# A change to a kernel

A Trainium2 kernel in raw Bass. Each change is traced through the code before it is run; then its result is given, and at the end why.

## The inputs

The reference program's inputs, by name, type and shape:

~~~text
x: float32 [8, 128, 256]
fside_S2_0: float32 [128]
ctx_2048: float32 [8, 128, 256]
L0_attn_Wq: float32 [256, 256]
L0_attn_bq: float32 [256]
L0_attn_Bq: float32 [16, 256]
L0_attn_Aq: float32 [256, 16]
L0_attn_Wk: float32 [256, 256]
L0_attn_bk: float32 [256]
L0_attn_Bk: float32 [16, 256]
L0_attn_Ak: float32 [256, 16]
L0_attn_Wv: float32 [256, 256]
L0_attn_bv: float32 [256]
L0_attn_Bv: float32 [16, 256]
L0_attn_Av: float32 [256, 16]
L0_attn_Wo: float32 [256, 256]
L0_attn_bo: float32 [256]
L0_attn_Bo: float32 [16, 256]
L0_attn_Ao: float32 [256, 16]
L0_xattn_k: float32 [16, 256]
L0_ffn_wg: float32 [256, 8]
L0_ffn_w1: float32 [8, 128, 256]
L0_ffn_w2: float32 [8, 256, 128]
~~~

## The kernel

This version passes the check below. Parts that the changes do not touch are left out, as marked.

~~~python
from contextlib import ExitStack
import concourse.bass as bass
from concourse import mybir
F32 = mybir.dt.float32
F32R = mybir.dt.float32r
I32 = mybir.dt.int32
ALU = mybir.AluOpType
ACT = mybir.ActivationFunctionType
AX = mybir.AxisListType
B = 8
S = 128
D = 256
C = D // 128
HEADS, HD = 16, 16
GROUPS = 4
GH = HEADS // GROUPS
RANK = 16
LORA = 8.0 / RANK
SCALE = HD ** -0.5
NH = 16
CH = S // NH
E, TOP, HID = 8, 4, 128
EPS = 1e-5
NEWTON = 3
NEWTON_OPS = 1 + 4 * NEWTON
MATS = 4
Q, K, V, O = range(MATS)
HALVES = 2
HB = B // HALVES
CONV_BUFS = 4
TOEP_SLOTS = CONV_BUFS
EXPERT_BUFS = 4
HID_BUFS = 4
WARM = 13
AHEAD = 2
FFN_W = C * E * HID + E * D
W_PARTS = 8
W_PART = FFN_W // W_PARTS
IDENT, BLOCK, HMASK, TRI, CONSTS = 0, 128, 256, 264, 328
def program(nc, x, xT, ctx_rows, ctx_cols, WT, loraB, loraA, bqk, bvo, skip_bias, toep, ffnT, wgT, consts, out):
    with ExitStack() as stack:
        def sb(name, shape, dt=F32):
            return stack.enter_context(nc.sbuf_tensor(name, shape, dt))
        def sem(name):
            return stack.enter_context(nc.semaphore(name))
# ... lines 46 to 60 left out
        wg_sb = sb("wg_sb", [128, C, E])
        const_sb = sb("const_sb", [128, CONSTS])
        ident = const_sb[:, IDENT:IDENT + 128]
# ... lines 64 to 81 left out
        x2 = x_sb
        stats = sb("stats", [S, HB, 6])
        moments = sb("moments", [S, HB, 2])
        nw_v = sb("nw_v", [S, HB])
        nw_h = sb("nw_h", [S, HB])
        nw_a = sb("nw_a", [S, HB])
        rstd = sb("rstd", [S, HB])
        minus_half = sb("minus_half", [S, HB])
        three_halves = sb("three_halves", [S, HB])
        vT = sb("vT", [128, B, C, S])
        skip_ctx = sb("skip_ctx", [S, B, D])
        gated = direct = skip_ctx
        z = sb("z", [128, 2, HB * C * CH * CH])
        mixT = vT
        x2T = kM[:, 0].rearrange("p c e w s -> p c (e w s)")
        x2T_hi = sb("x2T_hi", [128, C, B * S], F32R)
        x2T_lo = sb("x2T_lo", [128, C, B * S], F32R)
        gateT = sb("gateT", [E, B * S])
        gate = sb("gate", [S, B, E])
        above = sb("above", [S, B, E * E])
        ties = sb("ties", [S, B, E * E])
        rank = sb("rank", [S, B, E])
        chosen = sb("chosen", [S, B, E])
        top = sb("top", [S, B])
        soft = sb("soft", [S, B, E])
        total = sb("total", [S, B])
        weight = sb("weight", [S, B, E])
# ... lines 109 to 112 left out
        bank = [stack.enter_context(nc.psum_tensor(f"bank{i}", [128, 512], F32)) for i in range(8)]
        ps_scores, ps_turned = bank[0:2], bank[2:4]
        ps_attn, ps_qk, ps_v, ps_o = bank[4], bank[5], bank[6], bank[7]
        ps_lora = bank[4:8]
        ps_conv, ps_turn = bank[0:4], bank[6:8]
        ps_hidden, ps_expert = bank[4:6], bank[0:4]
        ld_w, ld_lora, ld_small, ld_const = [sem("ld_wqk"), sem("ld_wvo")], sem("ld_lora"), sem("ld_small"), sem("ld_const")
        ld_x, ld_ctx, ld_wg, ld_ffn = sem("ld_x"), sem("ld_ctx"), sem("ld_wg"), sem("ld_ffn")
        ld_xT = [sem("ld_xT0"), sem("ld_xT1")]
        ld_toep = [sem(f"ld_toep{i}") for i in range(TOEP_SLOTS)]
        stored = sem("stored")
        lora_done, w_ready, cleared, xb_ready = sem("lora_done"), sem("w_ready"), sem("cleared"), sem("xb_ready")
        warm_ready = sem("warm_ready")
        qk_done, v_done, qk_ready, v_ready, kM_ready = (
            sem("qk_done"), sem("v_done"), sem("qk_ready"), sem("v_ready"), sem("kM_ready"))
        scores_done, max_ready, shifted_ready, probs_ready, turned_done, probsT_ready = (
            sem("scores_done"), sem("max_ready"), sem("shifted_ready"), sem("probs_ready"), sem("turned_done"),
            sem("probsT_ready"))
        pv_done, inv_ready, attnT_ready, o_done = sem("pv_done"), sem("inv_ready"), sem("attnT_ready"), sem("o_done")
        x1_summed, x1_ready = sem("x1_summed"), sem("x1_ready")
        guessed, newton = sem("guessed"), sem("newton")
        vT_done, vT_ready, gated_ready, blocks_done, direct_ready, base_ready = (
            sem("vT_done"), sem("vT_ready"), sem("gated_ready"), sem("blocks_done"), sem("direct_ready"),
            sem("base_ready"))
        kv_ready, conv_done, z_ready, mixT_ready = sem("kv_ready"), sem("conv_done"), sem("z_ready"), sem("mixT_ready")
        mix_done, x2_summed, x2_ready = sem("mix_done"), sem("x2_summed"), sem("x2_ready")
        x2T_done, x2T_ready, gateT_done, gateT_ready, gate_done, gating, gate_exp = (
            sem("x2T_done"), sem("x2T_ready"), sem("gateT_done"), sem("gateT_ready"), sem("gate_done"),
            sem("gating"), sem("gate_exp"))
# ... lines 142 to 145 left out
        def half(n):
            return slice(HB * n, HB * n + HB)
        def w1(t, c, e):
            return t[:, c * E * HID + e * HID:c * E * HID + (e + 1) * HID]
        def w2(t, e):
            return t[:, C * E * HID + e * D:C * E * HID + (e + 1) * D]
        block = stack.enter_context(nc.Block())
        @block.sync
        def _(sp):
# ... lines 155 to 163 left out
            for u in range(TOEP_SLOTS):
                sp.dma_start(toep_sb[:, u], toep[u]).then_inc(ld_toep[u], 16)
            sp.dma_start(wg_sb[:], wgT).then_inc(ld_wg, 16)
            sp.dma_start(ffn_sb[:], ffnT[:, 0:FFN_W // 2]).then_inc(ld_ffn, 16)
            with sp.Fori(2, B - 1, 2) as i:
# ... lines 169 to 186 left out
        def _(act):
# ... lines 188 to 207 left out
            def vT_out(b):
                act.wait_ge(vT_done, b + 1)
                nc.scalar.copy(vT[:, bass.ds(b, 1)].rearrange("p o c s -> p (o c s)"), ps_v[:, D:2 * D]
                               ).then_inc(vT_ready, 1)
            def weights_hi(part, second):
                nc.scalar.copy(ffn_hi[:, bass.ds(W_PART * part, W_PART)],
                               ffn_sb[:, bass.ds(W_PART * (part - W_PARTS // 2 * second), W_PART)]).then_inc(w_hi_ready, 1)
            def step(b, slot, before=2, last=False, part=None):
                for g in range(GROUPS):
                    G = GROUPS * b + g
                    exp(G, g % 2, before == 0 and g < 2)
                    if g == 0 and not last:
                        if before:
                            act.wait_ge(scores_done, GROUPS * b)
                            act.wait_ge(kM_ready, 4 * b)
                        qk_out(b + 1, 1 - slot)
                    if g == GROUPS - 1 and before == 2:
                        vT_out(b - 2)
                    turned_out(G, g % 2, before == 0 and g < 2)
                    if g == 2 and part is not None:
                        weights_hi(part, 0)
            act.wait_ge(warm_ready, 1)
            nc.scalar.activation(warmed[:], warm[:, 0:1], ACT.Exp)
            act.wait_ge(ld_small, 48)
            qk_out(0, 0)
            step(0, 0, before=0)
            act.wait_ge(ld_ctx, 32)
            nc.scalar.activation(skip_ctx[:].rearrange("p b d -> p (b d)"), ctx_r[:].rearrange("p b d -> p (b d)"),
                                 ACT.Copy, scale=skip_sb[:, 0:1]).then_inc(skip_ready, 1)
            step(1, 1, before=1)
            act.wait_ge(ld_ffn, 16)
            with act.Fori(2, B - 3, 2) as i:
                step(i, 0, part=i - 2)
# ... lines 241 to 243 left out
            vT_out(B - 2)
            act.wait_ge(ld_ffn, 32)
            weights_hi(W_PARTS // 2, 1)
            vT_out(B - 1)
            for part in range(W_PARTS // 2 + 1, W_PARTS):
                weights_hi(part, 1)
            def x2T_out(n):
                for q in range(2):
                    pair = 2 * n + q
                    act.wait_ge(x2T_done, pair + 1)
                    for t in (x2T, x2T_hi):
                        nc.scalar.copy(t[:].rearrange("p c (b s) -> p c b s", b=B)[:, :, 2 * pair:2 * pair + 2, :],
                                       ps_turn[q][:].rearrange("p (b c s) -> p c b s", b=2, c=C)).then_inc(x2T_ready, 1)
            def gateT_out(n):
                act.wait_ge(gateT_done, n + 1)
                nc.scalar.copy(gateT[:, n * 512:(n + 1) * 512], ps_turn[0][0:E, :]).then_inc(gateT_ready, 1)
            def gate_exponent(n):
                act.wait_ge(gating, GATING_OPS * n + GATE_SHIFTED)
                nc.scalar.activation(soft[:, half(n)], soft[:, half(n)], ACT.Exp).then_inc(gate_exp, 1)
            def relu(k, e, first=False):
                act.wait_ge(h_done, k + 1)
                if not first:
                    act.wait_ge(h_split, k - HID_BUFS + 1)
                    act.wait_ge(expert_done, k - HID_BUFS + 1)
                for t in (hT, hT_hi):
                    nc.scalar.activation(t[:, e % HID_BUFS], ps_hidden[e % 2][:, 0:2 * S], ACT.Relu).then_inc(h_ready, 1)
            x2T_out(0)
            for e in range(E):
                relu(e, e, e < HID_BUFS)
                if e == 0:
                    gateT_out(0)
                if e == 1:
                    gate_exponent(0)
                if e == 6:
                    x2T_out(1)
                if e == 7:
                    gateT_out(1)
                    gate_exponent(1)
            with act.Fori(1, B // 2) as p:
                for e in range(E):
                    relu(E * p + e, e)
        @block.gpsimd
        def _(pool):
            nc.gpsimd.memset(ones[:], 0.0).then_inc(cleared, 1)
            nc.gpsimd.memset(vz[:], 0.0).then_inc(cleared, 1)
            nc.gpsimd.memset(minus_half[:], -0.5).then_inc(cleared, 1)
            nc.gpsimd.memset(three_halves[:], 1.5).then_inc(cleared, 1)
            pool.wait_ge(cleared, 1)
            nc.gpsimd.memset(ones[:, 0, 0:HD], 1.0).then_inc(cleared, 1)
            nc.gpsimd.memset(ones[:, 1, HD:2 * HD], 1.0).then_inc(cleared, 1)
            def mask_keys(b, slot):
                for c in range(C):
                    pool.wait_ge(qk_ready, 4 * b + 2 * c + 2)
                    for e in range(2):
                        nc.gpsimd.tensor_tensor(
                            kM[:, slot, c, e], kT[:, slot, c].unsqueeze(1).to_broadcast([128, GH, S]),
                            head_mask[:, e].unsqueeze(2).to_broadcast([128, GH, S]), ALU.mult).then_inc(kM_ready, 1)
            def inverse_root(call, n, steps=range(NEWTON)):
                done = NEWTON_OPS * call
                v, hv, a, y = nw_v[:, 0:n], nw_h[:, 0:n], nw_a[:, 0:n], rstd[:, 0:n]
                if 0 in steps:
                    pool.wait_ge(guessed, call + 1)
                    nc.gpsimd.tensor_tensor(hv, v, minus_half[:, 0:n], ALU.mult).then_inc(newton, 1)
                for k in steps:
                    at = done + 1 + 4 * k
                    pool.wait_ge(newton, at)
                    nc.gpsimd.tensor_tensor(a, y, y, ALU.mult).then_inc(newton, 1)
                    pool.wait_ge(newton, at + 1)
                    nc.gpsimd.tensor_tensor(a, a, hv, ALU.mult).then_inc(newton, 1)
                    pool.wait_ge(newton, at + 2)
                    nc.gpsimd.tensor_tensor(a, a, three_halves[:, 0:n], ALU.add).then_inc(newton, 1)
                    pool.wait_ge(newton, at + 3)
                    nc.gpsimd.tensor_tensor(y, y, a, ALU.mult).then_inc(newton, 1)
            def base(b, slot):
                pool.wait_ge(direct_ready, b + 1)
                row = x1[:, bass.ds(b, 1), :].rearrange("p o d -> p (o d)")
                nc.gpsimd.tensor_tensor(row, x1_now[:, slot], direct[:, bass.ds(b, 1), :].rearrange("p o d -> p (o d)"),
                                        ALU.add).then_inc(base_ready, 1)
            def products(n, h, slot, first=False):
                k = NH * n + h
                if not first:
                    pool.wait_ge(conv_done, k - CONV_BUFS + 1)
                shape = [128, HB * C, CH, CH]
                at = lambda t: t[:, half(n), :, bass.ds(CH * h, CH)].rearrange("p b c i -> p (b c) i")
                nc.gpsimd.tensor_tensor(
                    kv[:, slot].rearrange("p (m i j) -> p m i j", i=CH, j=CH), at(vT).unsqueeze(3).to_broadcast(shape),
                    at(ctx_c).unsqueeze(2).to_broadcast(shape), ALU.mult).then_inc(kv_ready, 1)
            pool.wait_ge(ld_const, 16)
            mask_keys(0, 0)
            mask_keys(1, 1)
            def with_bias(b):
                one = x_sb[:, bass.ds(b, 1), :].rearrange("p o d -> p (o d)")
                nc.gpsimd.tensor_tensor(one, one, bvo_sb[:, 1], ALU.add).then_inc(xb_ready, 1)
            def gate_direct(b, slot):
                pool.wait_ge(x1_ready, b + 1)
                nc.gpsimd.tensor_tensor(gated[:, bass.ds(b, 1), :].rearrange("p o d -> p (o d)"), x1_now[:, slot],
                                        skip_ctx[:, bass.ds(b, 1), :].rearrange("p o d -> p (o d)"), ALU.mult
                                        ).then_inc(gated_ready, 1)
            def weights_lo(part, second):
                pool.wait_ge(w_hi_ready, part + 1)
                cut = bass.ds(W_PART * part, W_PART)
                whole = ffn_sb[:, bass.ds(W_PART * (part - W_PARTS // 2 * second), W_PART)]
                nc.gpsimd.tensor_tensor(ffn_lo[:, cut], whole, ffn_hi[:, cut].bitcast(F32), ALU.subtract
                                        ).then_inc(w_lo_ready, 1)
            pool.wait_ge(ld_x, 16)
            pool.wait_ge(ld_small, 48)
            with_bias(0)
            pool.wait_ge(cleared, 6)
            def step(b, slot, before=2, last=False, part=None):
                if not last:
                    pool.wait_ge(scores_done, GROUPS * b)
                    mask_keys(b + 1, 1 - slot)
                with_bias(b)
                if before == 2:
                    gate_direct(b - 2, slot)
                inverse_root(b - 1, 1)
                if part is not None:
                    weights_lo(part, 0)
                if before == 2:
                    base(b - 2, slot)
            step(1, 1, before=1)
            pool.wait_ge(skip_ready, 1)
            with pool.Fori(2, B - 3, 2) as i:
                step(i, 0, part=i - 2)
                step(i + 1, 1, part=i - 1)
            step(B - 2, 0)
            pool.wait_ge(ld_ctx, 32)
            pool.wait_ge(vT_ready, HB)
            products(0, 0, 0, True)
            products(0, 1, 1, True)
# ... lines 374 to 383 left out
            base(B - 1, 1)
            products(0, 7, 3)
            with pool.Fori(8, NH - 3, CONV_BUFS) as i:
                for u in range(CONV_BUFS):
                    products(0, i + u, u)
            pool.wait_ge(vT_ready, B)
            with pool.Fori(0, NH - 7, CONV_BUFS) as i:
                for u in range(CONV_BUFS):
                    products(1, i + u, u)
            inverse_root(B, HB)
            for u in range(CONV_BUFS):
                products(1, NH - CONV_BUFS + u, u)
            for part in range(W_PARTS // 2, W_PARTS):
                weights_lo(part, 1)
            def split_x2T(pair):
                pool.wait_ge(x2T_ready, 2 * pair + 2)
                at = lambda t: t[:, :, 2 * S * pair:2 * S * (pair + 1)]
                nc.gpsimd.tensor_tensor(at(x2T_lo), at(x2T), at(x2T_hi).bitcast(F32), ALU.subtract).then_inc(x2T_split, 1)
            def split_hidden(k, e, first=False):
                pool.wait_ge(h_ready, 2 * k + 2)
                if not first:
                    pool.wait_ge(expert_done, k - HID_BUFS + 1)
                u = e % HID_BUFS
                nc.gpsimd.tensor_tensor(hT_lo[:, u], hT[:, u], hT_hi[:, u].bitcast(F32), ALU.subtract).then_inc(h_split, 1)
            split_x2T(0)
            split_x2T(1)
            for e in range(E):
                split_hidden(e, e, e < HID_BUFS)
                if e == 1:
                    inverse_root(B + 1, HB)
                if e == 6:
                    split_x2T(2)
                    split_x2T(3)
            with pool.Fori(1, B // 2) as p:
                for e in range(E):
                    split_hidden(E * p + e, e)
# ... lines 420 to 423 left out
        def _(dve):
            def row(t, b):
                return t[:, bass.ds(b, 1), :].rearrange("p o d -> p (o d)")
            def statistics(rows):
                n = len(rows)
                dve.drain()
                for u, r in enumerate(rows):
                    nc.vector.bn_stats(stats[:, u], r)
                dve.drain()
                for u in range(n):
                    nc.vector.bn_aggr(moments[:, u], stats[:, u])
                dve.drain()
                v, y = nw_v[:, 0:n], rstd[:, 0:n]
                nc.vector.tensor_scalar(v, moments[:, 0:n, 1], EPS, None, ALU.add)
                dve.drain()
                nc.vector.tensor_scalar(y.bitcast(I32), v.bitcast(I32), -0.5, float(0x5F3759DF), ALU.mult,
                                        ALU.add).then_inc(guessed, 1)
            def layernorm(call, rows, outs, ready):
                dve.wait_ge(newton, NEWTON_OPS * (call + 1))
                for u, (r, o) in enumerate(zip(rows, outs)):
                    nc.vector.tensor_scalar(o, r, moments[:, u, 0:1], rstd[:, u:u + 1], ALU.subtract,
                                            ALU.mult).then_inc(ready, 1)
            nc.vector.memset(warm[:], 0.0).then_inc(warm_ready, 1)
            for m in range(MATS):
# ... lines 448 to 452 left out
            def v_out(b, slot):
                dve.wait_ge(v_done, b + 1)
                for e in range(2):
                    cut = lambda t: t.rearrange("p (c w e d) -> p c w e d", c=C, w=GH, e=2)[:, :, :, e, :]
                    nc.vector.tensor_tensor(vz[:, slot, :, e, :, HD * e:HD * (e + 1)], cut(ps_v[:, 0:D]),
                                            cut(bvo_sb[:, 0]), ALU.add).then_inc(v_ready, 1)
            def shift(G, par, first=False):
# ... lines 460 to 465 left out
                nc.vector.tensor_tensor(shifted[:, par].rearrange("p (h k) -> p h k", h=GH), scores,
                                        rowmax[:, par].unsqueeze(2).to_broadcast([S, GH, S]),
                                        ALU.subtract).then_inc(shifted_ready, 1)
            def normalise(b):
                dve.wait_ge(pv_done, GROUPS * b + GROUPS)
                nc.vector.reciprocal(inv_sum[:].rearrange("p c s -> p (c s)"), ps_attn[:, D:2 * D]).then_inc(inv_ready, 1)
                dve.wait_ge(inv_ready, b + 1)
                nc.vector.tensor_tensor(attnT[:].rearrange("p c s -> p (c s)"), ps_attn[:, 0:D],
                                        inv_sum[:].rearrange("p c s -> p (c s)"), ALU.mult).then_inc(attnT_ready, 1)
            def residual(b):
                dve.wait_ge(o_done, b + 1)
                nc.vector.tensor_tensor(row(x1, b), ps_o[:, 0:D], row(x_sb, b), ALU.add).then_inc(x1_summed, 1)
                statistics([row(x1, b)])
            def direct_out(b):
                dve.wait_ge(blocks_done, b + 1)
                nc.vector.tensor_tensor(row(direct, b), ps_o[:, D:2 * D], row(ctx_r, b), ALU.mult
                                        ).then_inc(direct_ready, 1)
            def step(b, slot, before=2, last=False):
                G = GROUPS * b
                shift(G, 0, before == 0)
                shift(G + 1, 1, before == 0)
                if before:
                    normalise(b - 1)
                shift(G + 2, 0)
                if not last:
                    v_out(b + 1, 1 - slot)
                if before == 2:
                    layernorm(b - 2, [row(x1, b - 2)], [x1_now[:, slot]], x1_ready)
                shift(G + 3, 1)
                if before:
                    dve.wait_ge(xb_ready, b)
                    residual(b - 1)
                if before == 2:
                    direct_out(b - 2)
            dve.wait_ge(ld_small, 48)
            dve.wait_ge(cleared, 6)
            v_out(0, 0)
            step(0, 0, before=0)
            step(1, 1, before=1)
            dve.wait_ge(ld_ctx, 32)
            with dve.Fori(2, B - 3, 2) as i:
                step(i, 0)
# ... lines 508 to 510 left out
            def query(n, h, k, par, first=False):
                dve.wait_ge(conv_done, k + 1)
                if not first:
                    dve.wait_ge(mixT_ready, k - 1)
                nc.vector.tensor_tensor(
                    z[:, par % 2].rearrange("p (m i j) -> p m i j", i=CH, j=CH),
                    ps_conv[par][:].rearrange("p (m i j) -> p m i j", i=CH, j=CH),
                    ctx_c[:, half(n), :, bass.ds(CH * h, CH)].rearrange("p b c i -> p (b c) i").unsqueeze(3)
                    .to_broadcast([128, HB * C, CH, CH]), ALU.mult).then_inc(z_ready, 1)
            def gather(n, h, k, par):
                dve.wait_ge(z_ready, k + 1)
                nc.vector.tensor_reduce(
                    mixT[:, half(n), :, bass.ds(CH * h, CH)].rearrange("p b c i -> p (b c) i"),
                    z[:, par % 2].rearrange("p (m i j) -> p m j i", i=CH, j=CH), AX.X, ALU.add).then_inc(mixT_ready, 1)
            def two_heads(n, h, u):
                k = NH * n + h
                first = isinstance(k, int) and k == 0
                query(n, h, k, u, first)
                query(n, h + 1, k + 1, u + 1, first)
                gather(n, h, k, u)
                gather(n, h + 1, k + 1, u + 1)
# ... lines 532 to 537 left out
            layernorm(B - 1, [x1[:, B - 1]], [x1_now[:, 1]], x1_ready)
            two_heads(0, 2, 2)
            direct_out(B - 1)
            with dve.Fori(CONV_BUFS, NH - 3, CONV_BUFS) as i:
                two_heads(0, i, 0)
                two_heads(0, i + 2, 2)
            def x2_sum(n):
                for b in range(HB * n, HB * n + HB):
                    if b % 2 == 0:
                        dve.wait_ge(mix_done, b // 2 + 1)
                    dve.wait_ge(base_ready, b + 1)
                    nc.vector.tensor_tensor(x2[:, b], ps_turn[b // 2 % 2][:, (b % 2) * D:(b % 2 + 1) * D], x1[:, b],
                                            ALU.add).then_inc(x2_summed, 1)
                statistics([x2[:, b] for b in range(HB * n, HB * n + HB)])
            def x2_norm(n):
                rows = [x2[:, b] for b in range(HB * n, HB * n + HB)]
                layernorm(B + n, rows, rows, x2_ready)
            two_heads(1, 0, 0)
            two_heads(1, 2, 2)
            x2_sum(0)
            with dve.Fori(CONV_BUFS, NH - 7, CONV_BUFS) as i:
                two_heads(1, i, 0)
                two_heads(1, i + 2, 2)
            x2_norm(0)
            two_heads(1, NH - 4, 0)
            two_heads(1, NH - 2, 2)
            x2_sum(1)
            def gates(n):
                count = [GATING_OPS * n]
                def link(ins):
                    count[0] += 1
                    ins.then_inc(gating, 1)
                    dve.wait_ge(gating, count[0])
                h = half(n)
                full, pair = [S, HB, E], [S, HB, E, E]
                four = lambda t: t[:, h].rearrange("p b (e f) -> p b e f", e=E)
                dve.wait_ge(gate_done, n + 1)
                link(nc.vector.tensor_copy(gate[:, h].rearrange("p b e -> p (b e)"), (ps_expert[3], ps_turn[1])[n][:, 0:HB * E]))
                link(nc.vector.tensor_reduce(top[:, h], gate[:, h], AX.X, ALU.max))
                link(nc.vector.tensor_tensor(soft[:, h], gate[:, h], top[:, h].unsqueeze(2).to_broadcast(full), ALU.subtract))
                theirs = gate[:, h].unsqueeze(2).to_broadcast(pair)
                own = gate[:, h].unsqueeze(3).to_broadcast(pair)
                link(nc.vector.tensor_tensor(four(above), theirs, own, ALU.is_gt))
                link(nc.vector.tensor_tensor(four(ties), theirs, own, ALU.is_equal))
                link(nc.vector.tensor_tensor(ties[:, h], ties[:, h], earlier.unsqueeze(1).to_broadcast([S, HB, E * E]),
                                             ALU.mult))
                link(nc.vector.tensor_tensor(above[:, h], above[:, h], ties[:, h], ALU.add))
                link(nc.vector.tensor_reduce(rank[:, h], four(above), AX.X, ALU.add))
                link(nc.vector.tensor_scalar(chosen[:, h], rank[:, h], float(TOP), None, ALU.is_lt))
                dve.wait_ge(gate_exp, n + 1)
                link(nc.vector.tensor_tensor(soft[:, h], soft[:, h], chosen[:, h], ALU.mult))
                link(nc.vector.tensor_reduce(total[:, h], soft[:, h], AX.X, ALU.add))
                link(nc.vector.reciprocal(total[:, h], total[:, h]))
                link(nc.vector.tensor_tensor(soft[:, h], soft[:, h], total[:, h].unsqueeze(2).to_broadcast(full), ALU.mult))
                link(nc.vector.tensor_scalar(weight[:, h], soft[:, h], 1.0, None, ALU.add))
                link(nc.vector.tensor_tensor(weight[:, h], weight[:, h], soft[:, h], ALU.subtract))
                link(nc.vector.tensor_tensor(weight[:, h], weight[:, h], chosen[:, h], ALU.mult))
            def combine(p, e, first=False):
                k = E * p + e
                dve.wait_ge(expert_done, k + 1)
                for u in range(2):
                    if not first:
                        dve.wait_ge(combined, 2 * k + u - 1)
                    nc.vector.scalar_tensor_tensor(
                        out=row(x2, 2 * p + u), in0=ps_expert[e % EXPERT_BUFS][:, u * D:(u + 1) * D],
                        scalar=row(weight, 2 * p + u)[:, e:e + 1], in1=row(x2, 2 * p + u),
                        op0=ALU.mult, op1=ALU.add).then_inc(combined, 1)
            def finish(p):
                layernorm(B + 2 + p, [row(x2, 2 * p + u) for u in range(2)],
                          [row(final, 2 * p + u) for u in range(2)], final_ready)
            gates(0)
            for e in range(E):
                combine(0, e, e == 0)
                if e == 1:
                    x2_norm(1)
                if e == 6:
                    gates(1)
            statistics([x2[:, 0], x2[:, 1]])
            with dve.Fori(1, B // 2) as p:
                for e in range(E):
                    combine(p, e)
# ... lines 619 to 623 left out
        def _(pe):
# ... lines 625 to 630 left out
            def lora(m):
                for c in range(C):
                    last = mm(ps_lora[m][:, c * D:(c + 1) * D], loraB_sb[:, m, c * 128:(c + 1) * 128], loraA_sb[:, m],
                              start=True, stop=True)
                last.then_inc(lora_done, 1)
# ... lines 636 to 646 left out
            def project_v(b, slot, first=False):
                if not first:
                    pe.wait_ge(v_ready, 2 * b)
                for d in range(C):
                    last = mm(ps_v[:, 0:D], xT_sb[:, slot, d], w_sb[:, V, d], start=(d == 0), stop=(d == C - 1))
                last.then_inc(v_done, 1)
            def scores(b, g, slot, first=False):
                c, e = g // 2, g % 2
                if e == 0:
                    pe.wait_ge(qk_ready, 4 * b + 2 * c + 1)
                pe.wait_ge(kM_ready, 4 * b + 2 * c + e + 1)
                if not first:
                    pe.wait_ge(shifted_ready, GROUPS * b + g - 1)
                mm(ps_scores[e][:], qT[:, slot, c], kM[:, slot, c, e].rearrange("p w s -> p (w s)"), start=True,
                   stop=True).then_inc(scores_done, 1)
# ... lines 662 to 668 left out
            def weigh(b, g, slot, first=False):
                c, e = g // 2, g % 2
                G = GROUPS * b + g
# ... lines 672 to 701 left out
            def step(b, slot, before=2, last=False):
                for g in range(GROUPS):
                    if g < GROUPS - 1:
                        scores(b, g + 1, slot, before == 0 and g == 0)
                    elif not last:
                        scores(b + 1, 0, 1 - slot)
                    if g == 0 and not last:
                        project_qk(b + 1, 1 - slot)
                    if g == 1 and not last:
                        project_v(b + 1, 1 - slot)
                    if g == 2 and before:
                        project_o(b - 1)
                    if g == GROUPS - 1 and before == 2:
                        turn_x1(b - 2, slot, B if last else b + 2)
                        sum_channels(b - 2, b)
                    turn(GROUPS * b + g, g % 2, before == 0 and g < 2)
                    if g > 0:
                        weigh(b, g - 1, slot, before == 0)
                    elif before:
                        weigh(b - 1, GROUPS - 1, 1 - slot)
                if before == 2:
                    pe.wait_ge(vT_ready, b - 1)
            for m in (Q, K, V):
                lora(m)
            pe.wait_ge(w_ready, K + 1)
            project_qk(0, 0, True)
            pe.wait_ge(w_ready, V + 1)
            project_v(0, 0, True)
            lora(O)
            pe.wait_ge(ld_const, 16)
            pe.wait_ge(cleared, 6)
            scores(0, 0, 0, True)
            step(0, 0, before=0)
            step(1, 1, before=1)
            with pe.Fori(2, B - 3, 2) as i:
                step(i, 0)
                step(i + 1, 1)
# ... lines 739 to 741 left out
            def convolve(k, slot, first=False):
                pe.wait_ge(ld_toep[slot], 4 * (k - slot) + 16)
                pe.wait_ge(kv_ready, k + 1)
                if not first:
                    pe.wait_ge(z_ready, k - CONV_BUFS + 1)
                near, far = toep_sb[:, slot, 0], toep_sb[:, slot, 1]
                chunk = lambda t, c: t.rearrange("p (b c n) -> p b c n", b=HB, c=C)[:, :, c]
                mm(ps_conv[slot][:], near, kv[:, slot], start=True, stop=False)
                mm(chunk(ps_conv[slot][:], 1), far, chunk(kv[:, slot], 0), start=False, stop=True).then_inc(conv_done, 1)
            convolve(0, 0, True)
            project_o(B - 1)
# ... lines 753 to 758 left out
            turn_x1(B - 1, 1, B)
            pe.wait_ge(direct_ready, B - 1)
            sum_channels(B - 1, B)
            with pe.Fori(CONV_BUFS, NH - 3, CONV_BUFS) as i:
                for u in range(CONV_BUFS):
                    convolve(i + u, u)
            def turn_mix(n):
                for b in range(HB * n, HB * n + HB):
                    for c in range(C):
                        at = (b % 2) * D + c * 128
                        last = turn_block(ps_turn[b // 2 % 2][:, at:at + 128], mixT[:, b, c], ident)
                    if b % 2:
                        last.then_inc(mix_done, 1)
            def turn_x2(n):
                for b in range(HB * n, HB * n + HB):
                    pe.wait_ge(x2_ready, b + 1)
                    for c in range(C):
                        at = (b % 2) * D + c * 128
                        last = turn_block(ps_turn[b // 2 % 2][:, at:at + 128], x2[:, b, c * 128:(c + 1) * 128], ident)
                    if b % 2:
                        last.then_inc(x2T_done, 1)
            def gate_columns(n):
                pe.wait_ge(x2T_ready, 4 * n + 4)
                for c in range(C):
                    last = mm(ps_turn[0][0:E, :], wg_sb[:, c], x2T[:, c, n * 512:(n + 1) * 512], start=(c == 0),
                              stop=(c == C - 1))
                last.then_inc(gateT_done, 1)
            def gate_rows(n):
                pe.wait_ge(gateT_ready, n + 1)
                for q in range(HB):
                    b = HB * n + q
                    last = turn_block((ps_expert[3], ps_turn[1])[n][:, q * E:(q + 1) * E], gateT[:, b * S:(b + 1) * S], ident[0:E, 0:E])
                last.then_inc(gate_done, 1)
            for u in range(CONV_BUFS):
                convolve(NH + u, u)
            pe.wait_ge(mixT_ready, NH)
            pe.wait_ge(vT_ready, B)
            pe.wait_ge(direct_ready, B)
            turn_mix(0)
            with pe.Fori(CONV_BUFS, NH - 7, CONV_BUFS) as i:
                for u in range(CONV_BUFS):
                    convolve(NH + i + u, u)
            for u in range(CONV_BUFS):
                convolve(2 * NH - CONV_BUFS + u, u)
                if u == 1:
                    turn_x2(0)
# ... lines 805 to 808 left out
            def hidden(p, e, first=False):
                k = E * p + e
                if e == 0:
                    pe.wait_ge(x2T_split, p + 1)
                if not first:
                    pe.wait_ge(h_ready, 2 * k - 2)
                for c in range(C):
                    at = lambda t: t[:, c, bass.ds(2 * S * p, 2 * S)]
                    last = passes(ps_hidden[e % 2][:, 0:2 * S], w1(ffn_hi, c, e), w1(ffn_lo, c, e), at(x2T_hi), at(x2T_lo),
                                  c == 0, c == C - 1)
                last.then_inc(h_done, 1)
# ... lines 820 to 829 left out
            def pair_of_entries(p, first=False, last=False):
                for e in range(E):
                    if e + AHEAD < E:
                        hidden(p, e + AHEAD)
                    elif not last:
                        hidden(p + 1, e + AHEAD - E)
                    if first and e == 3:
                        pe.wait_ge(gating, 1)
                    expert(p, e, first and e < EXPERT_BUFS)
                    if first and e == 4:
                        turn_x2(1)
                    if first and e == 5:
                        gate_columns(1)
                    if first and e == 6:
                        gate_rows(1)
            pe.wait_ge(ld_wg, 16)
            pe.wait_ge(w_lo_ready, B)
            hidden(0, 0, True)
            hidden(0, 1, True)
            gate_columns(0)
            pe.wait_ge(z_ready, 2 * NH)
            gate_rows(0)
            pe.wait_ge(mixT_ready, 2 * NH)
            turn_mix(1)
            pair_of_entries(0, first=True)
            with pe.Fori(1, B // 2 - 1) as p:
                pair_of_entries(p)
            pair_of_entries(B // 2 - 1, last=True)
GATE_SHIFTED = 3
GATING_OPS = 16
INS = ["x", "xT", "ctx_rows", "ctx_cols", "WT", "loraB", "loraA", "bqk", "bvo", "skip_bias", "toep", "ffnT", "wgT",
       "consts"]
def kernel(**inputs):
    import numpy as np
    import concourse.bacc as bacc
    from concourse.bass_utils import run_bass_kernel_spmd
    a = {k: np.asarray(v) for k, v in inputs.items()}
    x, ctx = a["x"], a["ctx_2048"]
    names = "qkvo"
    chunked = lambda t: t.reshape(C, 128, -1).transpose(1, 0, 2)
    k = a["L0_xattn_k"]
    padded = np.zeros((NH, 128 + D), k.dtype)
    padded[:, 128:] = k
    m, l = np.arange(128)[:, None], np.arange(128)[None, :]
    toep = np.stack([padded[:, 128 + 128 * part + l - m] for part in range(2)], axis=2)
    consts = np.zeros((128, CONSTS), np.float32)
    p = np.arange(128)
    consts[p, IDENT + p] = 1
    consts[:, BLOCK:BLOCK + 128] = p[:, None] // CH == p[None, :] // CH
    for e in range(2):
        for w in range(GH):
            consts[:, HMASK + GH * e + w] = p // HD == 2 * w + e
    ex = np.arange(E)
    consts[:, TRI:TRI + E * E] = (ex[None, :] < ex[:, None]).reshape(-1)[None, :]
    arrays = {
        "x": x,
        "xT": x.reshape(B, S, C, 128).transpose(0, 3, 2, 1),
        "ctx_rows": ctx,
        "ctx_cols": ctx.reshape(B, S, C, 128).transpose(3, 0, 2, 1),
        "WT": np.stack([chunked(a[f"L0_attn_W{n}"].T) for n in names], axis=1),
        "loraB": np.stack([a[f"L0_attn_B{n}"] for n in names], axis=1),
        "loraA": np.stack([a[f"L0_attn_A{n}"].T for n in names], axis=1),
        "bqk": np.stack([a[f"L0_attn_b{n}"].reshape(C, 128).T for n in "qk"], axis=1),
        "bvo": np.stack([a[f"L0_attn_b{n}"] for n in "vo"], axis=0),
        "skip_bias": a["fside_S2_0"].reshape(S, 1),
        "toep": toep,
        "ffnT": np.concatenate([chunked(a["L0_ffn_w1"].transpose(2, 0, 1).reshape(D, E * HID)).reshape(128, -1),
                                a["L0_ffn_w2"].transpose(2, 0, 1).reshape(HID, -1)], axis=1),
        "wgT": chunked(a["L0_ffn_wg"]),
        "consts": consts,
    }
    arrays = {f"in_{n}": np.ascontiguousarray(v) for n, v in arrays.items()}
    nc = bacc.Bacc("TRN2", target_bir_lowering=False, num_devices=1)
    args = [nc.dram_tensor(f"in_{n}", arrays[f"in_{n}"].shape, mybir.dt.from_np(arrays[f"in_{n}"].dtype),
                           kind="ExternalInput").ap() for n in INS]
    out = nc.dram_tensor("out", (B, S, D), F32, kind="ExternalOutput").ap()
    program(nc, *args, out)
    r = run_bass_kernel_spmd(nc, [arrays], core_ids=[0])
    return r.results[0]["out"]
~~~

## The check

Each version is built for the chip and then run in the instruction-level simulator with its race detector on. The run must end, and the outputs must be finite and agree with the reference within bounds. A version can fail by a data race, a semaphore race, a deadlock, NaN or inf, wrong values, a read of memory that it has not written, or a refusal by the build. The simulator fills memory that was never written with NaN and refuses most reads of bytes that still belong to an earlier tile.

## Change 1, to the kernel above

~~~diff
--- before.py
+++ after.py
@@ -88,6 +88,8 @@
         rstd = sb("rstd", [S, HB])
         minus_half = sb("minus_half", [S, HB])
         three_halves = sb("three_halves", [S, HB])
+        minus_one = sb("minus_one", [S, HB])
+        offset = sb("offset", [S, HB])
         vT = sb("vT", [128, B, C, S])
         skip_ctx = sb("skip_ctx", [S, B, D])
         gated = direct = skip_ctx
@@ -116,6 +118,7 @@
         ps_lora = bank[4:8]
         ps_conv, ps_turn = bank[0:4], bank[6:8]
         ps_hidden, ps_expert = bank[4:6], bank[0:4]
+        ps_gates_T, ps_gates = (ps_hidden[1], ps_turn[0]), (ps_expert[3], ps_turn[1])
         ld_w, ld_lora, ld_small, ld_const = [sem("ld_wqk"), sem("ld_wvo")], sem("ld_lora"), sem("ld_small"), sem("ld_const")
         ld_x, ld_ctx, ld_wg, ld_ffn = sem("ld_x"), sem("ld_ctx"), sem("ld_wg"), sem("ld_ffn")
         ld_xT = [sem("ld_xT0"), sem("ld_xT1")]
@@ -131,6 +134,7 @@
         pv_done, inv_ready, attnT_ready, o_done = sem("pv_done"), sem("inv_ready"), sem("attnT_ready"), sem("o_done")
         x1_summed, x1_ready = sem("x1_summed"), sem("x1_ready")
         guessed, newton = sem("guessed"), sem("newton")
+        offset_mult, offset_ready = sem("offset_mult"), sem("offset_ready")
         vT_done, vT_ready, gated_ready, blocks_done, direct_ready, base_ready = (
             sem("vT_done"), sem("vT_ready"), sem("gated_ready"), sem("blocks_done"), sem("direct_ready"),
             sem("base_ready"))
@@ -247,6 +251,11 @@
             vT_out(B - 1)
             for part in range(W_PARTS // 2 + 1, W_PARTS):
                 weights_hi(part, 1)
+            def x2_norm(n):
+                act.wait_ge(offset_ready, n + 1)
+                for q in range(HB):
+                    nc.scalar.activation(x2[:, HB * n + q], x2[:, HB * n + q], ACT.Identity, bias=offset[:, q:q + 1],
+                                         scale=rstd[:, q:q + 1]).then_inc(x2_ready, 1)
             def x2T_out(n):
                 for q in range(2):
                     pair = 2 * n + q
@@ -256,7 +265,7 @@
                                        ps_turn[q][:].rearrange("p (b c s) -> p c b s", b=2, c=C)).then_inc(x2T_ready, 1)
             def gateT_out(n):
                 act.wait_ge(gateT_done, n + 1)
-                nc.scalar.copy(gateT[:, n * 512:(n + 1) * 512], ps_turn[0][0:E, :]).then_inc(gateT_ready, 1)
+                nc.scalar.copy(gateT[:, n * 512:(n + 1) * 512], ps_gates_T[n][0:E, :]).then_inc(gateT_ready, 1)
             def gate_exponent(n):
                 act.wait_ge(gating, GATING_OPS * n + GATE_SHIFTED)
                 nc.scalar.activation(soft[:, half(n)], soft[:, half(n)], ACT.Exp).then_inc(gate_exp, 1)
@@ -267,13 +276,15 @@
                     act.wait_ge(expert_done, k - HID_BUFS + 1)
                 for t in (hT, hT_hi):
                     nc.scalar.activation(t[:, e % HID_BUFS], ps_hidden[e % 2][:, 0:2 * S], ACT.Relu).then_inc(h_ready, 1)
+            x2_norm(0)
             x2T_out(0)
+            gateT_out(0)
             for e in range(E):
                 relu(e, e, e < HID_BUFS)
-                if e == 0:
-                    gateT_out(0)
                 if e == 1:
                     gate_exponent(0)
+                if e == 5:
+                    x2_norm(1)
                 if e == 6:
                     x2T_out(1)
                 if e == 7:
@@ -288,6 +299,7 @@
             nc.gpsimd.memset(vz[:], 0.0).then_inc(cleared, 1)
             nc.gpsimd.memset(minus_half[:], -0.5).then_inc(cleared, 1)
             nc.gpsimd.memset(three_halves[:], 1.5).then_inc(cleared, 1)
+            nc.gpsimd.memset(minus_one[:], -1.0).then_inc(cleared, 1)
             pool.wait_ge(cleared, 1)
             nc.gpsimd.memset(ones[:, 0, 0:HD], 1.0).then_inc(cleared, 1)
             nc.gpsimd.memset(ones[:, 1, HD:2 * HD], 1.0).then_inc(cleared, 1)
@@ -314,6 +326,11 @@
                     nc.gpsimd.tensor_tensor(a, a, three_halves[:, 0:n], ALU.add).then_inc(newton, 1)
                     pool.wait_ge(newton, at + 3)
                     nc.gpsimd.tensor_tensor(y, y, a, ALU.mult).then_inc(newton, 1)
+            def row_offset(call):
+                pool.wait_ge(newton, NEWTON_OPS * (call + 1))
+                nc.gpsimd.tensor_tensor(offset[:], moments[:, :, 0], rstd[:], ALU.mult).then_inc(offset_mult, 1)
+                pool.wait_ge(offset_mult, call - B + 1)
+                nc.gpsimd.tensor_tensor(offset[:], offset[:], minus_one[:], ALU.mult).then_inc(offset_ready, 1)
             def base(b, slot):
                 pool.wait_ge(direct_ready, b + 1)
                 row = x1[:, bass.ds(b, 1), :].rearrange("p o d -> p (o d)")
@@ -348,7 +365,7 @@
             pool.wait_ge(ld_x, 16)
             pool.wait_ge(ld_small, 48)
             with_bias(0)
-            pool.wait_ge(cleared, 6)
+            pool.wait_ge(cleared, 7)
             def step(b, slot, before=2, last=False, part=None):
                 if not last:
                     pool.wait_ge(scores_done, GROUPS * b)
@@ -387,14 +404,15 @@
                 for u in range(CONV_BUFS):
                     products(0, i + u, u)
             pool.wait_ge(vT_ready, B)
-            with pool.Fori(0, NH - 7, CONV_BUFS) as i:
+            with pool.Fori(0, NH // CONV_BUFS - 1) as i:
                 for u in range(CONV_BUFS):
-                    products(1, i + u, u)
+                    products(1, CONV_BUFS * i + u, u)
+                weights_lo(i + W_PARTS // 2, 1)
             inverse_root(B, HB)
+            row_offset(B)
             for u in range(CONV_BUFS):
                 products(1, NH - CONV_BUFS + u, u)
-            for part in range(W_PARTS // 2, W_PARTS):
-                weights_lo(part, 1)
+            weights_lo(W_PARTS - 1, 1)
             def split_x2T(pair):
                 pool.wait_ge(x2T_ready, 2 * pair + 2)
                 at = lambda t: t[:, :, 2 * S * pair:2 * S * (pair + 1)]
@@ -409,8 +427,10 @@
             split_x2T(1)
             for e in range(E):
                 split_hidden(e, e, e < HID_BUFS)
-                if e == 1:
-                    inverse_root(B + 1, HB)
+                if 2 <= e < 2 + NEWTON:
+                    inverse_root(B + 1, HB, (e - 2,))
+                if e == 1 + NEWTON:
+                    row_offset(B + 1)
                 if e == 6:
                     split_x2T(2)
                     split_x2T(3)
@@ -498,7 +518,7 @@
                 if before == 2:
                     direct_out(b - 2)
             dve.wait_ge(ld_small, 48)
-            dve.wait_ge(cleared, 6)
+            dve.wait_ge(cleared, 7)
             v_out(0, 0)
             step(0, 0, before=0)
             step(1, 1, before=1)
@@ -541,56 +561,56 @@
             with dve.Fori(CONV_BUFS, NH - 3, CONV_BUFS) as i:
                 two_heads(0, i, 0)
                 two_heads(0, i + 2, 2)
-            def x2_sum(n):
-                for b in range(HB * n, HB * n + HB):
-                    if b % 2 == 0:
-                        dve.wait_ge(mix_done, b // 2 + 1)
+            def x2_sum(pair):
+                dve.wait_ge(mix_done, pair + 1)
+                for b in (2 * pair, 2 * pair + 1):
                     dve.wait_ge(base_ready, b + 1)
                     nc.vector.tensor_tensor(x2[:, b], ps_turn[b // 2 % 2][:, (b % 2) * D:(b % 2 + 1) * D], x1[:, b],
                                             ALU.add).then_inc(x2_summed, 1)
-                statistics([x2[:, b] for b in range(HB * n, HB * n + HB)])
-            def x2_norm(n):
-                rows = [x2[:, b] for b in range(HB * n, HB * n + HB)]
-                layernorm(B + n, rows, rows, x2_ready)
             two_heads(1, 0, 0)
             two_heads(1, 2, 2)
             x2_sum(0)
+            x2_sum(1)
+            statistics([x2[:, b] for b in range(HB)])
             with dve.Fori(CONV_BUFS, NH - 7, CONV_BUFS) as i:
                 two_heads(1, i, 0)
                 two_heads(1, i + 2, 2)
-            x2_norm(0)
             two_heads(1, NH - 4, 0)
             two_heads(1, NH - 2, 2)
-            x2_sum(1)
             def gates(n):
                 count = [GATING_OPS * n]
-                def link(ins):
+                def issue(ins, reads_next=None):
                     count[0] += 1
                     ins.then_inc(gating, 1)
-                    dve.wait_ge(gating, count[0])
+                    if reads_next is not None:
+                        dve.wait_ge(gating, GATING_OPS * n + reads_next)
+                def link(ins):
+                    issue(ins, count[0] + 1 - GATING_OPS * n)
                 h = half(n)
                 full, pair = [S, HB, E], [S, HB, E, E]
                 four = lambda t: t[:, h].rearrange("p b (e f) -> p b e f", e=E)
-                dve.wait_ge(gate_done, n + 1)
-                link(nc.vector.tensor_copy(gate[:, h].rearrange("p b e -> p (b e)"), (ps_expert[3], ps_turn[1])[n][:, 0:HB * E]))
-                link(nc.vector.tensor_reduce(top[:, h], gate[:, h], AX.X, ALU.max))
-                link(nc.vector.tensor_tensor(soft[:, h], gate[:, h], top[:, h].unsqueeze(2).to_broadcast(full), ALU.subtract))
                 theirs = gate[:, h].unsqueeze(2).to_broadcast(pair)
                 own = gate[:, h].unsqueeze(3).to_broadcast(pair)
-                link(nc.vector.tensor_tensor(four(above), theirs, own, ALU.is_gt))
-                link(nc.vector.tensor_tensor(four(ties), theirs, own, ALU.is_equal))
+                dve.wait_ge(gate_done, n + 1)
+                link(nc.vector.tensor_copy(gate[:, h].rearrange("p b e -> p (b e)"), ps_gates[n][:, 0:HB * E]))
+                issue(nc.vector.tensor_reduce(top[:, h], gate[:, h], AX.X, ALU.max))
+                issue(nc.vector.tensor_tensor(four(above), theirs, own, ALU.is_gt))
+                issue(nc.vector.tensor_tensor(four(ties), theirs, own, ALU.is_equal), 2)
+                issue(nc.vector.tensor_tensor(soft[:, h], gate[:, h], top[:, h].unsqueeze(2).to_broadcast(full),
+                                              ALU.subtract), 4)
                 link(nc.vector.tensor_tensor(ties[:, h], ties[:, h], earlier.unsqueeze(1).to_broadcast([S, HB, E * E]),
                                              ALU.mult))
                 link(nc.vector.tensor_tensor(above[:, h], above[:, h], ties[:, h], ALU.add))
                 link(nc.vector.tensor_reduce(rank[:, h], four(above), AX.X, ALU.add))
-                link(nc.vector.tensor_scalar(chosen[:, h], rank[:, h], float(TOP), None, ALU.is_lt))
+                issue(nc.vector.tensor_scalar(chosen[:, h], rank[:, h], float(TOP), None, ALU.is_lt))
                 dve.wait_ge(gate_exp, n + 1)
-                link(nc.vector.tensor_tensor(soft[:, h], soft[:, h], chosen[:, h], ALU.mult))
+                link(nc.vector.scalar_tensor_tensor(out=soft[:, h], in0=rank[:, h], scalar=float(TOP), in1=soft[:, h],
+                                                    op0=ALU.is_lt, op1=ALU.mult))
                 link(nc.vector.tensor_reduce(total[:, h], soft[:, h], AX.X, ALU.add))
                 link(nc.vector.reciprocal(total[:, h], total[:, h]))
                 link(nc.vector.tensor_tensor(soft[:, h], soft[:, h], total[:, h].unsqueeze(2).to_broadcast(full), ALU.mult))
-                link(nc.vector.tensor_scalar(weight[:, h], soft[:, h], 1.0, None, ALU.add))
-                link(nc.vector.tensor_tensor(weight[:, h], weight[:, h], soft[:, h], ALU.subtract))
+                link(nc.vector.scalar_tensor_tensor(out=weight[:, h], in0=soft[:, h], scalar=1.0, in1=soft[:, h],
+                                                    op0=ALU.add, op1=ALU.subtract))
                 link(nc.vector.tensor_tensor(weight[:, h], weight[:, h], chosen[:, h], ALU.mult))
             def combine(p, e, first=False):
                 k = E * p + e
@@ -605,11 +625,12 @@
             def finish(p):
                 layernorm(B + 2 + p, [row(x2, 2 * p + u) for u in range(2)],
                           [row(final, 2 * p + u) for u in range(2)], final_ready)
+            x2_sum(2)
             gates(0)
+            x2_sum(3)
+            statistics([x2[:, b] for b in range(HB, B)])
             for e in range(E):
                 combine(0, e, e == 0)
-                if e == 1:
-                    x2_norm(1)
                 if e == 6:
                     gates(1)
             statistics([x2[:, 0], x2[:, 1]])
@@ -729,7 +750,7 @@
             project_v(0, 0, True)
             lora(O)
             pe.wait_ge(ld_const, 16)
-            pe.wait_ge(cleared, 6)
+            pe.wait_ge(cleared, 7)
             scores(0, 0, 0, True)
             step(0, 0, before=0)
             step(1, 1, before=1)
@@ -762,13 +783,12 @@
             with pe.Fori(CONV_BUFS, NH - 3, CONV_BUFS) as i:
                 for u in range(CONV_BUFS):
                     convolve(i + u, u)
-            def turn_mix(n):
-                for b in range(HB * n, HB * n + HB):
+            def turn_mix(pair):
+                for b in (2 * pair, 2 * pair + 1):
                     for c in range(C):
                         at = (b % 2) * D + c * 128
                         last = turn_block(ps_turn[b // 2 % 2][:, at:at + 128], mixT[:, b, c], ident)
-                    if b % 2:
-                        last.then_inc(mix_done, 1)
+                last.then_inc(mix_done, 1)
             def turn_x2(n):
                 for b in range(HB * n, HB * n + HB):
                     pe.wait_ge(x2_ready, b + 1)
@@ -780,14 +800,14 @@
             def gate_columns(n):
                 pe.wait_ge(x2T_ready, 4 * n + 4)
                 for c in range(C):
-                    last = mm(ps_turn[0][0:E, :], wg_sb[:, c], x2T[:, c, n * 512:(n + 1) * 512], start=(c == 0),
+                    last = mm(ps_gates_T[n][0:E, :], wg_sb[:, c], x2T[:, c, n * 512:(n + 1) * 512], start=(c == 0),
                               stop=(c == C - 1))
                 last.then_inc(gateT_done, 1)
             def gate_rows(n):
                 pe.wait_ge(gateT_ready, n + 1)
                 for q in range(HB):
                     b = HB * n + q
-                    last = turn_block((ps_expert[3], ps_turn[1])[n][:, q * E:(q + 1) * E], gateT[:, b * S:(b + 1) * S], ident[0:E, 0:E])
+                    last = turn_block(ps_gates[n][:, q * E:(q + 1) * E], gateT[:, b * S:(b + 1) * S], ident[0:E, 0:E])
                 last.then_inc(gate_done, 1)
             for u in range(CONV_BUFS):
                 convolve(NH + u, u)
@@ -795,6 +815,7 @@
             pe.wait_ge(vT_ready, B)
             pe.wait_ge(direct_ready, B)
             turn_mix(0)
+            turn_mix(1)
             with pe.Fori(CONV_BUFS, NH - 7, CONV_BUFS) as i:
                 for u in range(CONV_BUFS):
                     convolve(NH + i + u, u)
@@ -843,20 +864,20 @@
                     if first and e == 6:
                         gate_rows(1)
             pe.wait_ge(ld_wg, 16)
+            gate_columns(0)
+            pe.wait_ge(mixT_ready, 2 * NH)
+            turn_mix(B // 4)
+            gate_rows(0)
+            turn_mix(B // 4 + 1)
             pe.wait_ge(w_lo_ready, B)
             hidden(0, 0, True)
             hidden(0, 1, True)
-            gate_columns(0)
-            pe.wait_ge(z_ready, 2 * NH)
-            gate_rows(0)
-            pe.wait_ge(mixT_ready, 2 * NH)
-            turn_mix(1)
             pair_of_entries(0, first=True)
             with pe.Fori(1, B // 2 - 1) as p:
                 pair_of_entries(p)
             pair_of_entries(B // 2 - 1, last=True)
-GATE_SHIFTED = 3
-GATING_OPS = 16
+GATE_SHIFTED = 5
+GATING_OPS = 14
 INS = ["x", "xT", "ctx_rows", "ctx_cols", "WT", "loraB", "loraA", "bqk", "bvo", "skip_bias", "toep", "ffnT", "wgT",
        "consts"]
 def kernel(**inputs):
~~~

### Trace

**Step 1, the diff in order.**
- New SBUF `minus_one`, `offset` ([S, HB]).
- PSUM aliases: `ps_gates_T` = bank 5 and bank 6, `ps_gates` = bank 3 and bank 7.
- New semaphores `offset_mult`, `offset_ready`.
- ACT: gains `x2_norm`; `gateT_out(0)` moves ahead of the relus and reads bank 5.
- Pool: a fifth first-round memset, `row_offset`, `weights_lo` folded into a loop of 3, Newton steps spread over e = 2, 3, 4.
- `cleared` thresholds go from 6 to 7.
- DVE: `x2_sum` per pair, `x2_norm` removed, `gates` reordered with `issue`/`link`, the last sums placed around `gates(0)`.
- PE: `turn_mix` per pair, gate matmuls moved before `hidden(0, 0)`, the `z_ready` wait removed.
- `GATE_SHIFTED` 5, `GATING_OPS` 14.

**Step 2, clears.** Five memsets plus two on `ones` give `cleared` = 7, which all three waits now name. `minus_one` is read on Pool only after `pool.wait_ge(cleared, 7)`.

**Step 3, `row_offset`.** For call B it waits for all of call B's Newton ops, multiplies `moments[:, :, 0]` by `rstd`, waits `offset_mult` 1, then negates. For call B+1 the wait is 2. All operands are SBUF, as GpSimd requires. Can the second call overwrite `offset` while `x2_norm(0)` reads it? Pool is then past `split_hidden(4)`, which follows `x2T_split`, `x2T_ready`, `x2_ready` 4. That closes it.

**Step 4, `x2_norm` on ACT.** `scale*in + bias` with rstd and -mean*rstd is the normalisation. The page on ScalarE allows [128,1] pointer operands for both. `offset_ready` 1 follows `guessed`, which follows the DVE drain after `bn_stats`, so x2 is no longer being read. The second `statistics` rewrites `moments` and `rstd` only after `gates(0)`, whose `gate_done` follows all four `x2_ready` increments.

**Step 5, Pool loop.** i = 0, 1, 2: products 0..3, 4..7, 8..11 and parts 4, 5, 6; then part 7 alone. `w_hi_ready` reaches 5 to 8 from ACT after `vT_out`, which does not wait on these products. No cycle appears.

**Step 6, PSUM moves on PE.** `gate_columns(0)` writes bank 5; does `hidden(0, 1)` overwrite it too early? `gate_rows(0)` lies between and waits `gateT_ready` 1, after ACT's read of bank 5. `gate_rows(0)` writes bank 3, formerly guarded by `z_ready` 32; now `mixT_ready` 32 stands before it, and each `gather` waits `z_ready` k+1, so every query has read its bank. `turn_mix(2)` writes bank 6 and `turn_mix(3)` bank 7; `gate_columns(0)` waited `x2T_ready` 4, so ACT's reads are over. `x2_sum(2)` and `x2_sum(3)` wait `mix_done` 3 and 4. `turn_x2(1)` waits `x2_ready` 5..8, after those sums. The body of `expert` is left out; the printed `pe.wait_ge(gating, 1)` at e == 3 precedes its use of bank 3.

**Step 7, progress.** ACT reaches `x2_norm(1)` after relu 5. That needs `offset_ready` 2, made by Pool at e = 4, from statistics issued before `combine(0, 0)`. PE stops at `turn_x2(1)` only after `expert(0, 4)`, with `hidden(0, 6)` already issued. `gates(0)` needs `gate_exp` 1, made after relu 1, with `hidden(0, 1)` issued before the pair loop. From the printed lines, nothing circles.

**Step 8, counting `gates`.** Increments in order: 1 copy, 2 top, 3 above, 4 ties, 5 soft subtract, 6 ties mult, 7 above add, 8 rank, 9 chosen, 10 soft masked, 11 total, 12 reciprocal, 13 soft scaled, 14 weight (add and subtract fused), 15 weight times chosen. The old body had 16, and one fusion removes one: 15. The masking op was replaced rather than removed. The constant says 14. Does `link` compensate? Its argument is `count[0] + 1 - GATING_OPS * n`, and `issue` adds `GATING_OPS * n` back, so the target is `count[0] + 1` with count begun at 14n.

**Step 9, n = 0.** Waits are 1, 2 (before soft), 4 (before ties mult), 6, 7, 8, 10, ..., 15. Each covers its reader: soft needs top (2), ties mult needs ties (4), and wait 10 covers chosen. ACT waits 5, exactly the subtract. This call is sound, and leaves `gating` at 15.

**Step 10, n = 1.** Count starts at 14, while the semaphore holds 15. The copy into `gate` raises it to 16, yet its wait is for 15, already met. `tensor_reduce(top...)`, `above` and `ties` then read `gate` with no wait on the copy. The Trainium skill's VectorE page says the DRAIN does not make a same-engine read-after-write safe, so queue order does not close this. The next waits slip likewise: the wait before soft is 16, but top is increment 17.

**Step 11, across engines.** `gate_exponent(1)` waits 14 + 5 = 19. In this call, ties is increment 19 and the soft subtract 20. ACT may therefore run Exp in place on `soft[:, half(1)]` before or during DVE's write. Does another wait hold ACT back? On ACT, `gateT_out(1)` precedes it and ends before `gate_done` 2; neither depends on the subtract. DVE's `gate_exp` 2 wait comes later and orders the opposite direction. Nothing orders the two accesses. The last `weight` multiply is likewise waited for at 29 while it makes 30.

**Step 12, kind of failure.** All `gating` increments come from the one DVE stream and each target names one increment, merely the wrong one; targets are reachable, so no hang follows. The memory accesses are what go unordered.

**Step 13, forecast.** The other hunks close. The off-by-one in `GATING_OPS` should be met in `gates(1)`, first at `gate` between the copy and the reduce, then at `soft` between DVE and ACT. Wrong values could also follow, but the race detector should report a data race first.

Verdict before the run: it fails with a data race (chance of passing: 4 in 100).

### Result

The version failed with a data race.

~~~text
RaceCondition: Single-core race (core 0)
READ(gate) without proper synchronization with prior op WRITE(gate) which is DVE instruction #279, but this READ is only synchronized with DVE instructions through #276.
Prior Instruction I-2087 : DVE TensorCopy wait:S[gate_done]>=2 out=[dt.float32@gate_set+32:[[64, 128], [1, 32]]] in=[dt.float32@bank7_set:[[512, 128], [1, 32]]]  update:S[gating]++1
Current Instruction I-2089 : DVE TensorReduce wait:S[gating]>=15 out=[dt.float32@top_set+4:[[8, 128], [1, 4]]] in=[dt.float32@gate_set+32:[[64, 128], [8, 4], [1, 8]]] op=AluOpType.max axis=AxisListType.X  update:S[gating]++1
~~~

## Trying a fix

Steps 8 and 10 found this fault. DVE #279 is the `TensorCopy` into `gate` in `gates(1)`, the sixteenth `gating` increment; the `TensorReduce` waits only for 15, hence cover through #276. `GATING_OPS` must be 15; `GATE_SHIFTED = 5` is already right.

~~~diff
--- before.py
+++ after.py
@@ -878,5 +878,5 @@
             pair_of_entries(B // 2 - 1, last=True)
 GATE_SHIFTED = 5
-GATING_OPS = 14
+GATING_OPS = 15
 INS = ["x", "xT", "ctx_rows", "ctx_cols", "WT", "loraB", "loraA", "bqk", "bvo", "skip_bias", "toep", "ffnT", "wgT",
        "consts"]
~~~

With 15, call 1 counts from the value that call 0 leaves: the copy is waited for at 16, `top` at 17, `ties` at 19, the last multiply at 30. ACT waits for 20, the subtract in `soft`. No space or semaphore is added, and every target stays reachable. The remaining risk is a second fault behind the first, after `gates(1)`, or the changed rounding of `x2_norm` flipping a rank; both look small. Chance of passing: 92 in 100.

The patched version passed the check.

The pass confirms that a stride of 15 closes the reported race. It tests no hunk alone, and the patched version was not run on a chip. The patch cures the fault and gives up nothing of the change. The try's "hence cover through #276" is false: `gating` 15 comes from `gates(0)`. The cover likely comes from `combine(0, 6)`, whose second wait is for `combined` 12, made by `combine(0, 5)`.

## Why change 1 failed

The deciding rule comes from the code: the per-call stride must equal the increments per call. Before the change both were 16, and after each instruction `link` made DVE wait for that instruction's own increment, in the second call as in the first.

A chip would be exposed too. The Trainium skill's VectorE page says that the DRAIN does not make a same-engine read-after-write safe, with stale reads measured on trn2. That this copy and reduce would return stale values is likely, but not run.

The trace in hindsight. Steps 8, 10 and 11 decided it, and they hold. Step 11's second fault was real in the failing version by the code, though the message does not name it. The patched version lacks it: `GATING_OPS + GATE_SHIFTED` is 15 + 5 = 20, the subtract's own increment. Step 6 left bank 3's use in `expert` to an unprinted body. The pass of the patched version shows no checker objection to the other hunks; chip behaviour there is not run.

To carry over. When a change adds, fuses or removes instructions that increment a semaphore counted by a per-call constant, recount the increments in one call and check the second call's first wait against the value the first call leaves.
